# A change to a kernel

A Trainium2 kernel in raw Bass. Each change is traced through the code before it is run; then its result is given, and at the end why.

## The inputs

The reference program's inputs, by name, type and shape:

~~~text
x: float32 [128, 768]
src: int32 [2176]
dst: int32 [2176]
edge_attr_256: float32 [2176, 256]
L0_gnn_Wn: float32 [768, 768]
L0_gnn_bn: float32 [768]
L0_gnn_We: float32 [768, 256]
L0_gnn_be: float32 [768]
L0_gnn_W1: float32 [3, 768, 1536]
L0_gnn_b1: float32 [3, 768]
L0_gnn_ln_g: float32 [3, 768]
L0_gnn_ln_b: float32 [3, 768]
L0_gnn_W2: float32 [3, 768, 768]
L0_gnn_b2: float32 [3, 768]
L0_gnn_Wqkv: float32 [2304, 768]
L0_gnn_bqkv: float32 [2304]
L0_gnn_Wo: float32 [768, 768]
L0_gnn_bo: float32 [768]
L1_gnn_W: float32 [64, 64]
L1_gnn_attn_l: float32 [1, 12, 64]
L1_gnn_attn_r: float32 [1, 12, 64]
L1_gnn_W_res: float32 [64, 64]
L2_gnn_W1: float32 [768, 768]
L2_gnn_att_src1: float32 [768]
L2_gnn_att_dst1: float32 [768]
L2_gnn_b1: float32 [768]
L2_gnn_W2: float32 [768, 768]
L2_gnn_att_src2: float32 [768]
L2_gnn_att_dst2: float32 [768]
L2_gnn_b2: float32 [768]
L3_gnn_W1: float32 [768, 1024]
L3_gnn_a_src1: float32 [4, 256]
L3_gnn_a_dst1: float32 [4, 256]
L3_gnn_b1: float32 [1024]
L3_gnn_g1: float32 [1024]
L3_gnn_be1: float32 [1024]
L3_gnn_Wr1: float32 [768, 1024]
L3_gnn_br1: float32 [1024]
L3_gnn_W2: float32 [1024, 768]
L3_gnn_a_src2: float32 [1, 768]
L3_gnn_a_dst2: float32 [1, 768]
L3_gnn_b2: float32 [768]
L3_gnn_g2: float32 [768]
L3_gnn_be2: float32 [768]
L3_gnn_Wr2: float32 [1024, 768]
L3_gnn_br2: float32 [768]
~~~

## The kernel

This version passes the check below. Parts that the changes do not touch are left out, as marked.

~~~python
import concourse.bass as bass
from concourse import mybir
from contextlib import ExitStack
F32 = mybir.dt.float32
BF16 = mybir.dt.bfloat16
F32R = mybir.dt.float32r
I32 = mybir.dt.int32
ALU = mybir.AluOpType
ACT = mybir.ActivationFunctionType
AX = mybir.AxisListType
P = 128
D = 768
DE = 256
E = 2176
EC = E // P
KC = D // P
HALF = D // 2
HC = 3
LAYERS = 3
H0, DH = 8, 96
H1, O1 = 12, 64
H3, O3 = 4, 256
D3 = H3 * O3
K3 = D3 // P
SLOPE = 0.2
EPS = 1e-5
MASKED = -1e30
UNIT = 1536
REGION = 9
RING = 2 * REGION
# ... lines 31 to 37 stand in the diff
    return (0 if u < U_Q else u // REGION % 2) * REGION * UNIT + u % REGION * UNIT
LATE = [*range(U_V, U_V + 3), *range(U_WO, U_WO + 3), *range(U_G1, U_R1), *range(U_G2, U_END)]
def high_place(u):
    if U_V <= u < U_V + 3:
        return (u - U_V) * UNIT
    if U_WO <= u < U_WO + 3:
# ... lines 44 to 51 left out
ROWS = [
    [("bn", D)] + [("b1", LAYERS * D), ("b2", LAYERS * D)] + [("bo", D), ("c2b", D)],
    [("bqkv", 3 * D), ("g1b", D3), ("g2b", D), ("r2b", D), ("ln2b", D)],
]
ROW_BASE = [0, 32]
ROW_LEN = [sum(n for _, n in g) for g in ROWS]
ROW_COLS = [n // P for n in ROW_LEN]
# ... lines 59 to 65 left out
COL_LNB = COL_LNG + LAYERS * KC
COL_R1B = COL_LNB + LAYERS * KC
COLS = COL_R1B + K3
ATT_AT = {"c1": (0, 2 * D), "c2": (2 * D, 2 * D), "g1": (4 * D, 2 * D3), "g2": (4 * D + 2 * D3, 2 * D)}
CONV = {"c1": 0, "c2": 1, "g1": 2, "g2": 3}
W_START, W_WEIGHTS, W_HOTS, W_NORM, W_PROB, W_BLOCK, W_COPY, W_B1 = 8, 12, 8, 10, 4, 12, 2, 6
# ... lines 72 to 74 left out
def gnn_kernel(nc, x_in, src_in, dst_in, edge_in, stream_in, cols_in, rows_in, blk_in, blka_in, att_in, out):
    ctx = ExitStack()
    with ctx:
# ... lines 78 to 80 left out
        def sem(name):
            if name not in sems:
                sems[name] = ctx.enter_context(nc.semaphore(name))
            return sems[name]
        def sb_under(name, shape, parts):
            with nc.sbuf_tensor(name, shape, F32) as whole:
                pass
            return whole, [sb(*p) for p in parts]
# ... lines 89 to 94 left out
        row3 = sb("row3", [P, max(ROW_LEN)], BF16)
        ones3 = sb("ones3", [P, P], BF16)
        parts = sb("parts", [P, 3, sum(ROW_COLS)], BF16)
        cols = sb("cols", [P, COLS])
        lncol = sb("lncol", [P, 2 * KC])
        warm = sb("warm", [P, 512], BF16)
        ident = sb("ident", [P, P])
        identb = sb("identb", [P, P], BF16)
        onesf = sb("onesf", [P, P])
# ... lines 104 to 106 left out
        cnt = sb("cnt", [P, P])
        cnt_self = sb("cnt_self", [P, P])
        cntT = sb("cntT", [P, P])
        mixT = sb("mixT", [P, P])
        mask1 = sb("mask1", [P, 4, P], BF16)
        mask2 = sb("mask2", [P, 4, P], BF16)
        deg = sb("deg", [P, 1])
        degB = sb("degB", [P, P])
        x = sb("x", [P, D])
        nodes = sb("nodes", [P, D])
        actT = sb("actT", [P, KC, P])
        hidT = sb("hidT", [P, K3, P])
        norm = sb("norm", [P, D3])
        edge_sum = norm[:, 0:DE]
        edge_sumT = norm[:, DE:2 * DE].rearrange("p (k n) -> p k n", k=2)
# ... lines 122 to 133 left out
        blk = sb("blk", [P, 2 * O1])
        blka = sb("blka", [O1, 2 * O1 + 2 * H1])
        wlr = sb("wlr", [P, 2 * H1])
        RG = 2 * H1 * P + 4 * D + 4 * H0 * P - D
        with nc.sbuf_tensor("edge_parts", [P, EC * (2 * P + DE)], F32R) as edge_parts:
# ... lines 139 to 145 left out
        def part(at, n):
            return region[:, at:at + n]
        dst_hot = edge_parts[:, 0:EC * P].rearrange("p (k n) -> p k n", k=EC)
        src_edge = edge_parts[:, EC * P:EC * (2 * P + DE)].rearrange("p (k n) -> p k n", k=EC)
        E0 = (REGION - 3) * UNIT
        features = ring[:, E0:E0 + EC * DE].rearrange("p (k n) -> p k n", k=EC)
        features_low = lows_r[:, E0:E0 + EC * DE].rearrange("p (k n) -> p k n", k=EC)
        assert EC * DE <= 3 * UNIT
        TAIL = EC * (2 * P + DE)
        rows_f, rows_r = part(TAIL, sum(ROW_COLS)), part(TAIL + sum(ROW_COLS), sum(ROW_COLS))
        colf, maskf = part(TAIL + 2 * sum(ROW_COLS), P), part(TAIL + 2 * sum(ROW_COLS) + P, 2 * P)
        assert TAIL + 2 * sum(ROW_COLS) + 3 * P <= RG
        junk = [nodes[:, 0:HALF], nodes[:, HALF:D]]
        w_l = part(0, H1 * P).rearrange("p (h n) -> p h n", h=H1)
        w_r = part(H1 * P, H1 * P).rearrange("p (h n) -> p h n", h=H1)
        A0 = 2 * H1 * P
# ... lines 162 to 164 left out
        e12 = part(A0, H1 * P).rearrange("p (h n) -> p h n", h=H1)
        alphaT12 = part(A0 + H1 * P, H1 * P).rearrange("p (h n) -> p h n", h=H1)
# ... lines 167 to 176 left out
        bank = [ctx.enter_context(nc.psum_tensor(f"bank{i}", [P, 512], F32)) for i in range(8)]
        A, T, G = bank[0:4], bank[4:6], bank[6:8]
        NB = [G[0], G[1], A[0], A[1]]
        scratch = nc.dram_tensor("row_parts", [3, sum(ROW_LEN)], BF16).ap()
        block = ctx.enter_context(nc.Block())
        @block.sync
        def _(sp):
            def load(row, at, j):
                sp.dma_start(ring[:, at:at + UNIT],
                             stream_in[bass.ds(row, 1), :, :].rearrange("o p n -> (o p) n")
                             ).then_inc(sem(f"weights{j}_in"), 16)
            def load_edges(i):
                k = slice(EDGE_CUTS[i], EDGE_CUTS[i + 1])
                sp.dma_start(features[:, k, :], edge_in[:, k, :]).then_inc(sem(f"edges{i}_in"), 16)
# ... lines 191 to 227 stand in the diff
                           2 * l + 1 + (j // 3 if j < 6 else int(j > 6)))
                sp.nop(nofuse=True)
                sp.wait_ge(sem(f"weights{j}_in"), 16 * l + (32 if j < PRELUDE else 16))
                sp.nop(nofuse=True)
            with sp.Fori(0, LAYERS - 1) as l:
                for j in range(REGION):
                    layer_read(l, j)
                    load(l * REGION + (PRELUDE + REGION + j), j * UNIT, j)
            def follow(u):
                j = u % REGION
                sp.wait_ge(sem(f"weights{j}_in"), 16 * (u // REGION - (0 if j < PRELUDE else 1)))
                load(unit_index(u), place(u), j)
            for u in range(U_Q, U_V):
                layer_read(LAYERS - 1, u % REGION)
                load(unit_index(u), place(u), u % REGION)
            load_vectors("c2")
            for u in range(U_C1, U_C2):
                sp.wait_ge(sem(f"weights{u % REGION}_in"), 16 * (U_Q // REGION + (1 if u % REGION < PRELUDE else 0)))
                load(unit_index(u), place(u), u % REGION)
            for u in range(U_V, U_V + 3):
                layer_read(LAYERS - 1, u % REGION)
                load(unit_index(u), place(u), u % REGION)
            for u in range(U_C2, U_C2 + 3):
                follow(u)
            sp.wait_ge(sem("q_proj"), 2)
            for u in range(U_WO, U_WO + 3):
                follow(u)
            sp.wait_ge(sem("v_proj"), 2)
            for u in (*range(U_G1, U_G1 + 3), *range(U_G1 + 6, U_G1 + REGION)):
                follow(u)
            sp.wait_ge(sem("out_proj"), 2)
            for u in range(U_G1 + 3, U_G1 + 6):
                follow(u)
            sp.wait_ge(sem("b1_agg"), 2)
            load_vectors("g1")
            load_vectors("g2")
            sp.dma_start(gain2, att_in[:, GAIN2_AT:GAIN2_AT + D].partition_broadcast(P)).then_inc(sem("gain2_in"), 16)
            sp.wait_ge(sem("c1_proj"), 2)
            sp.wait_ge(sem("c1_watt"), 1)
            for u in range(U_R2 + 1, U_R2 + 3):
                follow(u)
            sp.wait_ge(sem("c2_proj"), 1)
            sp.wait_ge(sem("c2_watt"), 1)
            follow(U_R2 + 3)
            sp.wait_ge(sem("g1_proj"), 2)
            for u in range(U_G1 + REGION, U_R2 + 1):
                follow(u)
            for i in range(2):
                sp.wait_ge(sem("out_ready"), i + 1)
                sp.dma_start(out[:, i * HALF:(i + 1) * HALF], norm[:, i * HALF:(i + 1) * HALF]
                             ).then_inc(sem("out_stored"), 16)
            sp.wait_ge(sem("out_stored"), 32)
        @block.gpsimd
        def _(pool):
# ... lines 282 to 284 left out
            pool.memset(onesf[:, :], 1.0).then_inc(sem("constants"), 1)
# ... lines 286 to 300 left out
            pool.wait_ge(sem("edge_sums"), 1)
# ... lines 302 to 304 left out
            pool.wait_ge(sem("wlr"), 1)
# ... lines 306 to 315 left out
        def _(pe):
            def keep_warm(bank_, n):
                for _ in range(n):
                    pe.matmul(bank_[:, :], warm[:, 0:P], warm[:, :], start=True, stop=True)
            def arrived(u, j):
                pe.wait_ge(sem(f"weights{j}_in"), 16 * (u // REGION + (1 if j < PRELUDE else 0)))
            def add_row(dst, name, at, n, start=False, stop=True):
                g, off = ROW_AT[name]
                b = ROW_BASE[g]
                return pe.matmul(dst[:, 0:n], ones3[b:b + 3, :], row3[b:b + 3, bass.ds(at + off, n)],
                                 start=start, stop=stop)
            def products(u0, bank_, lhsT, chunks, half, w, ks, ready=None, stop=False):
                for k in ks:
                    b = (half * chunks + k) * w
                    u = u0 + b // UNIT
                    if b % UNIT == 0 or k == ks[0]:
                        arrived(u, u % REGION)
                    if ready is not None:
                        ready(k)
                    o = place(u) + b % UNIT
                    mm = pe.matmul(bank_[:, 0:w], lhsT[:, k, :], ring[:, o:o + w],
                                   start=(k == 0), stop=(stop and k == chunks - 1))
                return mm
            def project(u0, banks, lhsT, chunks, done, row=None, at=0, more=None, w=HALF, ready=None):
                for half in range(2):
                    mm = products(u0, banks[half], lhsT, chunks, half, w, range(chunks),
                                  ready if half == 0 else None, stop=row is None)
                    if row is not None:
                        mm = add_row(banks[half], row, at + half * w, w)
# ... lines 345 to 349 left out
            def late_products(u0, bank_, parts_, chunks, half, w, passes=("high", "low"), ready=None, ks=None,
                              stop=False):
                high, low = parts_
                ks = range(chunks) if ks is None else ks
                for which in passes:
                    for k in ks:
                        b = (half * chunks + k) * w
                        u = u0 + b // UNIT
                        wh, wl = high_place(u) + b % UNIT, place(u) + b % UNIT
                        if ready is not None:
                            ready(which, k)
                        if which == "high":
                            if (b % UNIT == 0 or k == ks[0]) and u in LATE:
                                pe.wait_ge(sem("late_low"), LATE.index(u) + 1)
                            elif b % UNIT == 0 or k == ks[0]:
                                layer_unit(LAYERS, u % REGION)
                            pe.matmul(bank_[:, 0:w], high[:, k, :], rounded(wh, w), start=(k == 0), stop=False)
                            mm = pe.matmul(bank_[:, 0:w], high[:, k, :], rounded(wl, w), start=False, stop=False)
                        else:
                            mm = pe.matmul(bank_[:, 0:w], low[:, k, :], rounded(wh, w), start=False,
                                           stop=(stop and k == chunks - 1))
                return mm
            def late_project(u0, banks, parts_, done, row, at, ready=None, more=None):
                for half in range(2):
                    late_products(u0, banks[half], parts_, KC, half, HALF, ready=ready if half == 0 else None)
                    add_row(banks[half], row, at + half * HALF, HALF).then_inc(sem(done), 1)
                    if more is not None:
                        more(half)
            def halves_of_actT(n):
                def ready(k):
                    if k % HC == 0:
                        pe.wait_ge(sem("actT"), n + k // HC)
                return ready
            def transposes(src, banks, done, per=HC, n=KC):
                for c in range(n):
                    mm = pe.transpose(banks[c // per][:, (c % per) * P:(c % per + 1) * P],
# ... lines 386 to 428 stand in the diff
                    o = place(U_WE) + k * D + c * P
                    mm = pe.matmul(A[2 + c // HC][:, (c % HC) * P:(c % HC + 1) * P], ring[:, o:o + P],
# ... lines 431 to 442 stand in the diff
                    ready()
                    if b % UNIT == 0 or k == 0:
                        layer_unit(l, b // UNIT)
                    pe.matmul(bank_[:, 0:HALF], high, highs_r[:, b:b + HALF],
                              start=(k == 0), stop=False)
                    pe.matmul(bank_[:, 0:HALF], high, lows_r[:, b:b + HALF],
                              start=False, stop=False)
                for k, (_, low, _, ready) in enumerate(xs):
                    b = b0 + k * HALF
                    ready()
                    pe.matmul(bank_[:, 0:HALF], low, highs_r[:, b:b + HALF],
                              start=False, stop=False)
                add_row(bank_, *bias).then_inc(sem(done), 1)
            def after(*waits):
                def ready():
                    for name, value in waits:
# ... lines 459 to 475 stand in the diff
                xs += [(agg_high[:, k, :], agg_low[:, k, :],
                        after(*([("agg_high", 2 * l + (1 + k // HC))] if k % HC == 0 else [])),
                        after(*([("agg_low", 2 * l + (1 + k // HC))] if k % HC == 0 else []))) for k in range(KC)]
                for half in range(2):
                    split_products(l, A[half], half * 2 * KC * HALF, xs, ("b1", l * D + half * HALF, HALF),
                                   "hidden_proj")
                keep_warm(A[2], W_NORM)
                for c in range(KC):
                    if c < 2:
                        pe.wait_ge(sem("hidden_norm_a"), 2 * l + (c + 1))
                    if c == HC:
                        pe.wait_ge(sem("hidden_norm_b"), l + 1)
                    pe.transpose(T[c // HC][:, (c % HC) * P:(c % HC + 1) * P], norm[:, c * P:(c + 1) * P],
                                 ident[:, :]).then_inc(sem("hidT_psum"), 1)
                xs = [(hid_high[:, k, :], hid_low[:, k, :],
                       after(("hid_high_a", HC * l + (k + 1)) if k < HC else ("hid_high_b", l + 1)),
                       after(("hid_low", 2 * l + (1 + k // HC)))) for k in range(KC)]
# ... lines 493 to 499 stand in the diff
                for c in range(HC):
                    cc = half * HC + c
                    mm = pe.transpose(T[half][:, c * P:(c + 1) * P], nodes[:, cc * P:(cc + 1) * P], ident[:, :])
                mm.then_inc(sem("actT_psum"), 1)
            late_project(U_Q, A[0:2], (act_high, act_low), "q_proj", "bqkv", 0,
                         lambda which, k: pe.wait_ge(sem("act_" + which), 2 * LAYERS + k // HC + 1)
                         if k % HC == 0 else None)
            project(U_K, A[2:4], actT, KC, "k_proj", "bqkv", D, ready=halves_of_actT(3))
            def head_transposes(src, banks, done):
                for h in range(H0):
                    mm = pe.transpose(banks[h // 4][0:DH, (h % 4) * P:(h % 4 + 1) * P],
                                      src[:, h * DH:(h + 1) * DH], ident[:, :])
# ... lines 512 to 519 left out
            late_project(U_V, G, (act_high, act_low), "v_proj", "bqkv", 2 * D, more=between)
# ... lines 521 to 528 left out
            for b in range(2):
                keep_warm(G[0], W_PROB)
                pe.wait_ge(sem("prob"), b + 1)
                for h in range(4 * b, 4 * b + 4):
                    mm = pe.transpose(T[b][:, (h % 4) * P:(h % 4 + 1) * P], prob[:, h, :], ident[:, :])
# ... lines 534 to 540 left out
            for half in range(2):
                pe.wait_ge(sem("attended"), half + 1)
                for c in range(HC):
                    cc = half * HC + c
                    mm = pe.transpose(G[half][:, c * P:(c + 1) * P], norm[:, cc * P:(cc + 1) * P], ident[:, :])
# ... lines 546 to 548 left out
            def x_transposes(n):
                keep_warm(G[0], W_BLOCK)
                for half in range(2):
                    pe.wait_ge(sem("x_ready"), 2 * n + half + 1)
                    for c in range(HC):
                        cc = half * HC + c
                        mm = pe.transpose(T[half][:, c * P:(c + 1) * P], x[:, cc * P:(cc + 1) * P], ident[:, :])
                    mm.then_inc(sem("actT_psum"), 1)
                keep_warm(G[0], W_COPY)
            x_transposes(0)
            pe.wait_ge(sem("actT"), 6)
# ... lines 560 to 563 left out
            for b in range(3):
                pe.matmul(EB[b][:, :], identb[:, :], mask1[:, :, :].rearrange("p h n -> p (h n)"),
                          start=True, stop=True)
                for h in range(4 * b, 4 * b + 4):
                    o = EB[b][:, (h % 4) * P:(h % 4 + 1) * P]
                    pe.matmul(o, w_l[:, h, :], actT[:, h // 2, :], start=False, stop=True, skip_group_check=True)
                    mm = pe.matmul(o, actT[:, h // 2, :], w_r[:, h, :], start=False, stop=True,
                                   skip_group_check=True)
# ... lines 572 to 620 left out
            def convolve(u0, banks, lhsT, name):
                products(u0, banks[0], lhsT, KC, 0, HALF, range(KC), stop=True).then_inc(sem(name + "_proj"), 1)
# ... lines 623 to 625 left out
                products(u0, banks[1], lhsT, KC, 1, HALF, [KC - 1], stop=True).then_inc(sem(name + "_proj"), 1)
                pe.wait_ge(sem("conv_alphaT"), CONV[name] + 1)
            x_transposes(1)
            pe.wait_ge(sem("actT"), 8)
# ... lines 630 to 640 left out
            for half in range(2):
# ... lines 642 to 644 left out
                add_row(A[half], "c2b", half * HALF, HALF).then_inc(sem("c2_agg"), 1)
            x_transposes(2)
            for half in range(2):
                late_products(U_G1, A[half], (act_high, act_low), KC, half, 512, stop=True, ready=None if half else (
                    lambda which, k: pe.wait_ge(sem("act_" + which), 2 * LAYERS + 3 + k // HC)
                    if k % HC == 0 else None)).then_inc(sem("g1_proj"), 1)
            pe.wait_ge(sem("actT"), 10)
# ... lines 652 to 668 left out
            for half in range(2):
                add_row(T[half], "g1b", half * 512, 512, start=True)
                pe.wait_ge(sem("conv_h"), 2 * CONV["g1"] + half + 1)
                for h in (2 * half, 2 * half + 1):
                    mm = pe.matmul(T[half][:, (h % 2) * O3:(h % 2 + 1) * O3], alphaT4[:, h, :],
                                   h_nat[:, h * O3:(h + 1) * O3], start=False, stop=True, skip_group_check=True)
                mm.then_inc(sem("g1_agg"), 1)
            keep_warm(A[0], W_NORM)
            for c in range(K3):
                if c % 4 == 0:
                    pe.wait_ge(sem("g1_norm"), c // 4 + 1)
                mm = pe.transpose(NB[c // 2][:, (c % 2) * P:(c % 2 + 1) * P], norm[:, c * P:(c + 1) * P],
                                  ident[:, :])
# ... lines 682 to 687 left out
            for half in range(2):
                late_products(U_G2, T[half], deep, K3, half, HALF, ["low"], stop=True, ready=None if half else (
# ... lines 690 to 693 left out
            def residual_rows(half):
                add_row(A[2 + half], "r2b", half * HALF, HALF, stop=False)
                add_row(A[2 + half], "ln2b", half * HALF, HALF).then_inc(sem("r2_proj"), 1)
            second_residual(0, ["high"])
            logits(G[0], 1, "g2")
            second_residual(0, ["low"])
            residual_rows(0)
            second_residual(1, ["high"], range(4))
            alpha_transposes(G[1], 1, "g2")
            second_residual(1, ["low"], range(4))
            pe.wait_ge(sem("conv_alphaT"), CONV["g2"] + 1)
            for i in range(2):
# ... lines 706 to 708 left out
                add_row(A[i], "g2b", i * HALF, HALF).then_inc(sem("g2_agg"), 1)
            second_residual(1, ["high", "low"], range(4, K3))
            residual_rows(1)
        @block.scalar
        def _(act):
            def copy_actT(n):
                for half in range(2):
                    act.wait_ge(sem("actT_psum"), n + half + 1)
                    act.copy(actT[:, half * HC:(half + 1) * HC, :].rearrange("p k n -> p (k n)"),
                             T[half][:, 0:HALF]).then_inc(sem("actT"), 1)
            def high_part(l, j):
                act.wait_ge(sem(f"weights{j}_in"), 16 * l + (32 if j < PRELUDE else 16))
# ... lines 721 to 742 stand in the diff
                    s = slice(half * HC, (half + 1) * HC)
                    act.wait_ge(sem("actT_psum"), 2 * l + (3 + half))
                    act.copy(act_high[:, s, :].rearrange("p k n -> p (k n)"), T[half][:, 0:HALF]
                             ).then_inc(sem("act_high"), 1)
                for half in range(2):
                    s = slice(half * HC, (half + 1) * HC)
                    act.wait_ge(sem("agg_full"), 2 * l + (half + 1))
                    act.copy(agg_high[:, s, :].rearrange("p k n -> p (k n)"),
                             agg_full[:, s, :].rearrange("p k n -> p (k n)")).then_inc(sem("agg_high"), 1)
                for j in range(3, REGION):
                    high_part(l, j)
                act.wait_ge(sem("hidden_proj"), 2 * l + 1)
                act.nop(nofuse=True)
                high_part(l + 1, 0)
                act.wait_ge(sem("ln_shift"), l + 1)
                act.activation(norm[:, HALF:D], A[1][:, 0:HALF], ACT.Identity, bias=mrs[:, 0:1],
                               scale=rstd[:, 0:1]).then_inc(sem("hidden_norm_b"), 1)
                act.wait_ge(sem("lncol"), 2 * l + 2)
                act.wait_ge(sem("hidT_psum"), KC * l + HC)
                for dst, done in ((hid_high, "hid_high_a"), (hidT, "hid_full")):
                    for c in range(HC):
                        act.activation(dst[:, c, :], T[0][:, c * P:(c + 1) * P], ACT.Relu,
                                       bias=lncol[:, KC + c:KC + c + 1], scale=lncol[:, c:c + 1]
                                       ).then_inc(sem(done), 1)
                for j in (1, 2):
                    high_part(l + 1, j)
            with act.Fori(0, LAYERS) as l:
                layer(l)
            def high_copies(n, banks, dst, src_ready, done):
                for half in range(2):
                    act.wait_ge(sem(src_ready), n + half + 1)
                    act.copy(dst[:, half * HC:(half + 1) * HC, :].rearrange("p k n -> p (k n)"),
                             banks[half][:, 0:HALF]).then_inc(sem(done), 1)
            def late_high(u):
                act.wait_ge(sem(f"weights{u % REGION}_in"), 16 * (u // REGION + (1 if u % REGION < PRELUDE else 0)))
                act.copy(rounded(high_place(u), UNIT), ring[:, place(u):place(u) + UNIT]
                         ).then_inc(sem("late_high"), 1)
            high_copies(2 * LAYERS + 2, T, act_high, "actT_psum", "act_high")
            copy_actT(2 * LAYERS + 2)
# ... lines 782 to 784 left out
            for half in range(2):
                act.wait_ge(sem("k_proj"), half + 1)
                act.copy(k_nat[:, half * HALF:(half + 1) * HALF], A[2 + half][:, 0:HALF]).then_inc(sem("k_nat"), 1)
            for u in range(U_WO, U_WO + 3):
                late_high(u)
            for b in range(2):
                act.wait_ge(sem("qT_psum"), b + 1)
                act.copy(qT[0:DH, 4 * b:4 * b + 4, :].rearrange("p h n -> p (h n)"), T[b][0:DH, :]
# ... lines 793 to 797 left out
            for half in range(2):
                act.wait_ge(sem("v_proj"), half + 1)
                act.copy(v_nat[:, half * HALF:(half + 1) * HALF], G[half][:, 0:HALF]).then_inc(sem("v_nat"), 1)
# ... lines 801 to 805 left out
            act.copy(probT[:, 0:4, :].rearrange("p h n -> p (h n)"), T[0][:, :]).then_inc(sem("probT"), 1)
            act.wait_ge(sem("probT_psum"), 2)
            act.copy(probT[:, 4:8, :].rearrange("p h n -> p (h n)"), T[1][:, :]).then_inc(sem("probT"), 1)
# ... lines 809 to 815 left out
            for b in range(3):
# ... lines 817 to 820 left out
                if b < 2:
                    act.wait_ge(sem("ft_psum"), b + 1)
                    act.copy(h_nat[:, b * HALF:(b + 1) * HALF], A[b][:, 0:HALF]).then_inc(sem("ft"), 1)
# ... lines 824 to 831 left out
            def copy_h(banks, w, half, name):
                act.wait_ge(sem(name + "_proj"), half + 1)
                act.copy(h_nat[:, half * w:(half + 1) * w], banks[half][:, 0:w]).then_inc(sem("conv_h"), 1)
# ... lines 835 to 852 left out
            copy_actT(2 * LAYERS + 6)
# ... lines 854 to 858 left out
            for c in range(HC):
                act.wait_ge(sem("c1_agg"), HC)
                act.activation(hidT[:, c, :], T[0][:, c * P:(c + 1) * P], ACT.Relu,
                               bias=cols[:, COL_C1B + c:COL_C1B + c + 1]).then_inc(sem("c1_outT_a"), 1)
# ... lines 863 to 868 left out
            high_copies(2 * LAYERS + 8, T, act_high, "actT_psum", "act_high")
            copy_actT(2 * LAYERS + 8)
# ... lines 871 to 881 left out
            for c in range(K3):
                if c % 2 == 0:
                    act.wait_ge(sem("g1_normT_psum"), c // 2 + 1)
                act.activation(hidT[:, c, :], NB[c // 2][:, (c % 2) * P:(c % 2 + 1) * P], ACT.Relu,
                               bias=cols[:, COL_G1B + c:COL_G1B + c + 1],
                               scale=cols[:, COL_G1G + c:COL_G1G + c + 1]).then_inc(sem("g1_relu"), 1)
# ... lines 888 to 895 left out
        def _(v):
            done = [0]
            def step(ins):
                done[0] = done[0] + 1
                ins.then_inc(sem("vector_step"), 1)
                v.wait_ge(sem("vector_step"), done[0])
# ... lines 902 to 907 stand in the diff
            cb = colf[:, :].unsqueeze(1).broadcast_to([P, EC, P])
            v.tensor_tensor(dst_hot, edge_f[:, EC:2 * EC].unsqueeze(2).broadcast_to([P, EC, P]), cb,
# ... lines 910 to 926 stand in the diff
                v.wait_ge(sem("weight_high"), REGION * l + (j + 1))
# ... lines 928 to 946 stand in the diff
            for i, m in enumerate((mask1, mask2)):
                v.tensor_copy(m[:, :, :], maskf[:, i * P:(i + 1) * P].unsqueeze(1).broadcast_to([P, 4, P])
                              ).then_inc(sem("masks"), 1)
            v.wait_ge(sem("blk_in"), 16)
            v.wait_ge(sem("bd_zero"), 1)
            for i in range(2):
# ... lines 953 to 960 stand in the diff
            for c in range(KC):
                if c % HC == 0:
                    v.wait_ge(sem("edge_proj"), c // HC + 1)
                ins = v.scalar_tensor_tensor(edge_term[:, c, :], degB[:, :], cols[:, COL_BE + c:COL_BE + c + 1],
                                             A[2 + c // HC][:, (c % HC) * P:(c % HC + 1) * P], ALU.mult, ALU.add)
            ins.then_inc(sem("edge_term"), 1)
            v.wait_ge(sem("edge_term"), 1)
            def row_variance():
                step(v.bn_aggr(mv[:, :], stats[:, :]))
                v.tensor_scalar(veps[:, :], mv[:, 1:2], EPS, None, ALU.add).then_inc(sem("ln_var"), 1)
# ... lines 971 to 973 left out
            def normalise(dst, src):
                return v.tensor_scalar(dst, src, mv[:, 0:1], rstd[:, 0:1], ALU.subtract, ALU.mult)
# ... lines 976 to 979 left out
            def low_copies(n, banks, high, low, high_ready, done):
                for half in range(2):
                    v.wait_ge(sem(high_ready), n + half + 1)
                    v.tensor_tensor(half_of(low, half), banks[half][:, 0:HALF], half_of(high, half).bitcast(F32),
                                    ALU.subtract).then_inc(sem(done), 1)
            def layer(l):
                v.tensor_copy(lncol[:, 0:KC], cols[:, bass.ds(l * KC + COL_LNG, KC)]).then_inc(sem("lncol"), 1)
                v.tensor_copy(lncol[:, KC:2 * KC], cols[:, bass.ds(l * KC + COL_LNB, KC)]).then_inc(sem("lncol"), 1)
                for half in range(2):
                    v.wait_ge(sem("agg_psum"), 2 * l + (half + 1))
                    v.tensor_tensor(half_of(agg_full, half), G[half][:, 0:HALF], half_of(edge_term, half), ALU.add
                                    ).then_inc(sem("agg_full"), 1)
                low_part(l, 2)
                for half in range(2):
                    v.wait_ge(sem("act_high"), 2 * l + (1 + half))
                    v.tensor_tensor(half_of(act_low, half), T[half][:, 0:HALF],
                                    half_of(act_high, half).bitcast(F32),
                                    ALU.subtract).then_inc(sem("act_low"), 1)
                for half in range(2):
                    v.wait_ge(sem("agg_high"), 2 * l + (half + 1))
                    v.tensor_tensor(half_of(agg_low, half), half_of(agg_full, half),
                                    half_of(agg_high, half).bitcast(F32), ALU.subtract).then_inc(sem("agg_low"), 1)
                for j in (3, 4, 5):
                    low_part(l, j)
                for half in range(2):
                    v.wait_ge(sem("hidden_proj"), 2 * l + (half + 1))
                    step(v.bn_stats(stats[:, 6 * half:6 * half + 6], A[half][:, 0:HALF]))
                    if half == 0:
                        low_part(l, 6)
                        low_part(l, 7)
                v.nop(nofuse=True)
                step(v.bn_aggr(mv[:, :], stats[:, :]))
                v.tensor_scalar(veps[:, :], mv[:, 1:2], EPS, None, ALU.add).then_inc(sem("ln_var"), 1)
# ... lines 1013 to 1019 left out
                for c in range(HC):
                    cc = HC + c
# ... lines 1022 to 1027 left out
                v.tensor_tensor(half_of(hid_low, 0), half_of(hidT, 0), half_of(hid_high, 0).bitcast(F32),
                                ALU.subtract).then_inc(sem("hid_low"), 1)
# ... lines 1030 to 1034 left out
                for half in range(2):
# ... lines 1036 to 1038 left out
                    v.tensor_tensor(nh, A[2 + half][:, 0:HALF], nh, ALU.add).then_inc(sem("nodes"), 1)
            LINKS = 4
            at = done[0]
# ... lines 1042 to 1050 left out
            def weigh(name, u0, blocks=range(2 * KC)):
                v.wait_ge(sem(name + "_att_in"), 16)
                for b in blocks:
# ... lines 1054 to 1058 left out
                    at = place(u) + b * HALF % UNIT
# ... lines 1060 to 1069 left out
                v.tensor_tensor(watt[name][:, :, 0:DST + 1:DST].rearrange("p k i -> p i k"), wpart[:, :, 0, :],
                                wpart[:, :, 1, :], ALU.add).then_inc(sem(name + "_watt"), 1)
                v.wait_ge(sem(name + "_watt"), 1)
            low_part(LAYERS, 2)
            v.wait_ge(sem("actT"), 4)
            low_copies(2 * LAYERS, T, act_high, act_low, "act_high", "act_low")
            v.wait_ge(sem("nodes"), 2 * LAYERS + 2)
            step(v.tensor_tensor(x[:, :], x[:, :], nodes[:, :], ALU.add))
            v.wait_ge(sem("actT_psum"), 2 * LAYERS + 4)
# ... lines 1079 to 1098 left out
            for b in range(2):
# ... lines 1100 to 1102 left out
                v.tensor_tensor(prob[:, 4 * b:4 * b + 4, :], sc,
                                small[:, 16 + 4 * b:20 + 4 * b].unsqueeze(2).broadcast_to([P, 4, P]),
                                ALU.subtract).then_inc(sem("score_shift"), 1)
# ... lines 1106 to 1162 left out
            def attention(heads, name, guard, in_logits=(), in_exponentials=()):
# ... lines 1164 to 1170 left out
                else:
                    ins = v.tensor_tensor(diag4[:, :, :], ident[:, :].unsqueeze(1).broadcast_to([P, heads, P]),
# ... lines 1173 to 1179 left out
                v.tensor_reduce(small[:, 8:8 + heads], e, AX.X, ALU.max, negate=True).then_inc(sem("conv_max"), 1)
# ... lines 1181 to 1195 left out
            def terms_of(heads, name, w):
                v.wait_ge(sem(name + "_att_in"), 16)
                o = 2 * w // heads if heads > 1 else w
                for half in range(2):
                    v.wait_ge(sem("conv_h"), 2 * CONV[name] + half + 1)
                    for i in range(2):
                        for h in range(w // o):
                            at = half * (w // o) + h
# ... lines 1204 to 1214 left out
            for c in range(HC):
                cc = HC + c
# ... lines 1217 to 1223 left out
            v.wait_ge(sem("actT"), 10)
# ... lines 1225 to 1243 left out
            for half in range(2):
# ... lines 1245 to 1248 left out
                v.tensor_tensor(deep_low[:, 4 * half:4 * half + 4, :].rearrange("p k n -> p (k n)"),
                                norm[:, half * 512:(half + 1) * 512],
                                deep_high[:, 4 * half:4 * half + 4, :].rearrange("p k n -> p (k n)").bitcast(F32),
                                ALU.subtract).then_inc(sem("deep_low"), 1)
# ... lines 1253 to 1266 left out
            for half in range(2):
                s = slice(half * HALF, (half + 1) * HALF)
                ins = v.scalar_tensor_tensor(norm[:, s], A[half][:, 0:HALF], mv[:, 0:1], gain2[:, s],
                                             ALU.subtract, ALU.mult)
            step(ins)
            v.wait_ge(sem("ln_rstd"), LAYERS + 5)
# ... lines 1273 to 1282 left out
def _np_inputs(inputs):
# ... lines 1284 to 1301 left out
    cols = np.concatenate([columns(a[n]) for n in ("L0_gnn_be", "L2_gnn_b1", "L3_gnn_g1", "L3_gnn_be1",
# ... lines 1303 to 1310 left out
    blk = np.concatenate([wt, wt], axis=0)
    blka = np.concatenate([W, W, a["L1_gnn_attn_l"][0].T, a["L1_gnn_attn_r"][0].T], axis=1)
# ... lines 1313 to 1331 left out
~~~

## The check

Each version is built for the chip and then run in the instruction-level simulator with its race detector on. The run must end, and the outputs must be finite and agree with the reference within bounds. A version can fail by a data race, a semaphore race, a deadlock, NaN or inf, wrong values, a read of memory that it has not written, or a refusal by the build. The simulator fills memory that was never written with NaN and refuses most reads of bytes that still belong to an earlier tile.

## Change 1, to the kernel above

~~~diff
--- before.py
+++ after.py
@@ -31,7 +31,8 @@
 U_WN, U_WE, U_LAYER, U_Q, U_K, U_V, U_WO, U_C1, U_C2 = 0, 3, 9, 36, 39, 42, 45, 48, 51
 U_G1, U_R1, U_G2, U_R2, U_END = 54, 58, 62, 66, 70
 PRELUDE = 4
-EDGE_CUTS = [0, EC // 2, EC]
+EDGE_CUTS = [0, 6, 12, EC]
+EDGE_PARTS = len(EDGE_CUTS) - 1
 def place(u):
     if u < PRELUDE:
         return (RING - PRELUDE + u) * UNIT
@@ -191,37 +192,25 @@
             def load_vectors(name):
                 at, n = ATT_AT[name]
                 sp.dma_start(att[name], att_in[:, at:at + n].partition_broadcast(P)).then_inc(sem(name + "_att_in"), 16)
+            sp.dma_start(x[:, :], x_in).then_inc(sem("x_in"), 16)
+            load(0, place(0), 0)
             sp.dma_start(edge_idx[:, EC:2 * EC], dst_in).then_inc(sem("dst_in"), 16)
             sp.dma_start(edge_idx[:, 0:EC], src_in).then_inc(sem("src_in"), 16)
-            sp.dma_start(x[:, :], x_in).then_inc(sem("x_in"), 16)
-            load_edges(0)
-            load(0, place(0), 0)
-            sp.dma_start(rows_f, rows_in).then_inc(sem("rows_in"), 16)
-            load_edges(1)
             load(1, place(1), 1)
-            sp.wait_ge(sem("row_parts"), 1)
-            at = col = 0
-            for g in range(2):
-                for j in range(3):
-                    sp.dma_start(scratch[j, at:at + ROW_LEN[g]].rearrange("(p c) -> p c", c=ROW_COLS[g]),
-                                 parts[:, j, col:col + ROW_COLS[g]]).then_inc(sem("row_scratch"), 16)
-                at += ROW_LEN[g]
-                col += ROW_COLS[g]
             load(2, place(2), 2)
-            sp.wait_ge(sem("row_scratch"), 96)
-            for g in range(2):
-                sp.dma_start(row3[ROW_BASE[g]:ROW_BASE[g] + 3, 0:ROW_LEN[g]],
-                             scratch[:, g * ROW_LEN[0]:g * ROW_LEN[0] + ROW_LEN[g]]).then_inc(sem("rows_ready"), 16)
-            load(3, place(3), 3)
-            sp.dma_start(cols[:, :], cols_in).then_inc(sem("cols_in"), 16)
-            sp.dma_start(blka[:, :], blka_in).then_inc(sem("blka_in"), 16)
-            sp.dma_start(blk[:, :], blk_in).then_inc(sem("blk_in"), 16)
+            for i in range(EDGE_PARTS):
+                load_edges(i)
             for j in range(REGION):
                 if j < PRELUDE:
                     sp.wait_ge(sem(f"weights{j}_in"), 16)
                 if j == REGION - 3:
                     sp.wait_ge(sem("edge_sums"), 1)
                 load(PRELUDE + j, j * UNIT, j)
+                if j == 0:
+                    load(3, place(3), 3)
+                    sp.dma_start(cols[:, :], cols_in).then_inc(sem("cols_in"), 16)
+                    sp.dma_start(blka[:, :], blka_in).then_inc(sem("blka_in"), 16)
+                    sp.dma_start(blk[:, :], blk_in).then_inc(sem("blk_in"), 16)
             load_vectors("c1")
             def layer_read(l, j):
                 sp.wait_ge(sem("hidden_proj" if j < 6 else "update_proj"),
@@ -386,43 +375,70 @@
                                       src[:, c * P:(c + 1) * P], ident[:, :])
                     if c % per == per - 1:
                         mm.then_inc(sem(done), 1)
+            def edge_counts():
+                for k in range(EC):
+                    mm = pe.matmul(A[2][:, 0:P], dst_hot[:, k, :], src_edge[:, k, 0:P], start=(k == 0), stop=True,
+                                   skip_group_check=True)
+                mm.then_inc(sem("cnt_psum"), 1)
             def edge_sums(i, low=False):
                 for k in range(EDGE_CUTS[i], EDGE_CUTS[i + 1]):
-                    o, moving = (P, features_low) if low else (0, src_edge)
-                    mm = pe.matmul(G[0][:, o:P + DE], dst_hot[:, k, :], moving[:, k, :],
+                    mm = pe.matmul(A[2][:, P:P + DE], dst_hot[:, k, :],
+                                   features_low[:, k, :] if low else src_edge[:, k, P:P + DE],
                                    start=(k == 0 and not low), stop=True, skip_group_check=True)
                 return mm
+            def edge_highs(i):
+                pe.wait_ge(sem("features_high"), i + 1)
+                edge_sums(i)
+            def edge_lows(i):
+                pe.wait_ge(sem("features_low"), i + 1)
+                return edge_sums(i, low=True)
             pe.wait_ge(sem("warm"), 1)
             keep_warm(A[3], W_START)
             pe.wait_ge(sem("x_in"), 16)
             pe.wait_ge(sem("ident"), 1)
             transposes(x, T, "actT_psum")
             keep_warm(A[3], W_WEIGHTS)
-            products(U_WN, A[0], actT, KC, 0, HALF, range(4), halves_of_actT(1))
-            keep_warm(A[3], W_HOTS)
-            for i in range(2):
-                pe.wait_ge(sem("one_hots"), 2)
-                pe.wait_ge(sem("features_high"), i + 1)
-                edge_sums(i)
-            for i in range(2):
-                pe.wait_ge(sem("features_low"), i + 1)
-                mm = edge_sums(i, low=True)
-            mm.then_inc(sem("edge_sums"), 1)
-            products(U_WN, A[0], actT, KC, 0, HALF, range(4, KC))
             pe.wait_ge(sem("constants"), 2)
-            pe.wait_ge(sem("rows_ready"), 32)
-            add_row(A[0], "bn", 0, HALF).then_inc(sem("node_proj"), 1)
+            for half in range(2):
+                products(U_WN, A[half], actT, KC, half, HALF, range(KC), None if half else halves_of_actT(1))
+            for half in range(2):
+                pe.wait_ge(sem("rows_ready"), 32)
+                add_row(A[half], "bn", half * HALF, HALF).then_inc(sem("node_proj"), 1)
+            pe.wait_ge(sem("one_hots"), 2)
+            edge_counts()
+            edge_highs(0)
+            edge_highs(1)
+            edge_lows(0)
             pe.wait_ge(sem("cnt"), 1)
-            pe.transpose(T[0][:, 0:P], cnt[:, :], ident[:, :]).then_inc(sem("graph_T"), 1)
+            pe.transpose(A[3][:, P:2 * P], cnt[:, :], ident[:, :]).then_inc(sem("graph_T"), 1)
+            edge_lows(1)
+            edge_highs(2)
+            pe.wait_ge(sem("cntT"), 1)
+            pe.matmul(A[3][:, 0:P], onesf[:, :], cntT[:, :], start=True, stop=True).then_inc(sem("deg_rows"), 1)
+            pe.wait_ge(sem("blka_in"), 16)
+            pe.matmul(A[3][:, 2 * P:2 * P + 2 * H1], blka[:, 0:P], blka[:, P:P + 2 * H1], start=True, stop=True
+                      ).then_inc(sem("wlr_psum"), 1)
+            edge_lows(2).then_inc(sem("edge_sums"), 1)
+            def fronts(l):
+                for half in range(2):
+                    pe.wait_ge(sem("nodes"), 2 * l + (half + 1))
+                    for c in range(HC):
+                        cc = half * HC + c
+                        mm = pe.transpose(T[half][:, c * P:(c + 1) * P], nodes[:, cc * P:(cc + 1) * P], ident[:, :])
+                    mm.then_inc(sem("actT_psum"), 1)
+                    for c in range(HC):
+                        cc = half * HC + c
+                        mm = pe.matmul(G[half][:, c * P:(c + 1) * P], nodes[:, cc * P:(cc + 1) * P], mixT[:, :],
+                                       start=True, stop=True)
+                    mm.then_inc(sem("agg_psum"), 1)
+            pe.wait_ge(sem("mixT"), 1)
+            fronts(0)
             pe.wait_ge(sem("edge_sum"), 1)
-            pe.transpose(T[1][:, 0:P], edge_sum[:, 0:P], ident[:, :])
-            pe.transpose(T[1][:, P:2 * P], edge_sum[:, P:2 * P], ident[:, :]).then_inc(sem("graph_T"), 1)
-            products(U_WN, A[1], actT, KC, 1, HALF, range(KC))
-            add_row(A[1], "bn", HALF, HALF).then_inc(sem("node_proj"), 1)
-            pe.wait_ge(sem("cntT"), 1)
-            pe.wait_ge(sem("nodes"), 1)
-            pe.matmul(A[0][:, 0:P], onesf[:, :], cntT[:, :], start=True, stop=True).then_inc(sem("deg_rows"), 1)
+            pe.transpose(A[1][:, 0:P], edge_sum[:, 0:P], ident[:, :])
+            pe.transpose(A[1][:, P:2 * P], edge_sum[:, P:2 * P], ident[:, :]).then_inc(sem("graph_T"), 1)
             pe.wait_ge(sem("edge_sumT"), 1)
+            pe.wait_ge(sem("degB"), 1)
+            pe.wait_ge(sem("wlr"), 1)
             arrived(U_WE, U_WE)
             for c in range(KC):
                 for k in range(2):
@@ -431,12 +447,6 @@
                                    edge_sumT[:, k, :], start=(k == 0), stop=(k == 1))
                 if c % HC == HC - 1:
                     mm.then_inc(sem("edge_proj"), 1)
-            pe.wait_ge(sem("blka_in"), 16)
-            pe.wait_ge(sem("degB"), 1)
-            pe.matmul(A[0][:, 0:2 * H1], blka[:, 0:P], blka[:, P:P + 2 * H1], start=True, stop=True
-                      ).then_inc(sem("wlr_psum"), 1)
-            pe.wait_ge(sem("mixT"), 1)
-            pe.wait_ge(sem("wlr"), 1)
             def split_products(l, bank_, b0, xs, bias, done):
                 for k, (high, _, ready, _) in enumerate(xs):
                     b = b0 + k * HALF
@@ -459,17 +469,6 @@
                         pe.wait_ge(sem(name), value)
                 return ready
             def layer(l):
-                for half in range(2):
-                    pe.wait_ge(sem("nodes"), 2 * l + (half + 1))
-                    for c in range(HC):
-                        cc = half * HC + c
-                        mm = pe.transpose(T[half][:, c * P:(c + 1) * P], nodes[:, cc * P:(cc + 1) * P], ident[:, :])
-                    mm.then_inc(sem("actT_psum"), 1)
-                    for c in range(HC):
-                        cc = half * HC + c
-                        mm = pe.matmul(G[half][:, c * P:(c + 1) * P], nodes[:, cc * P:(cc + 1) * P], mixT[:, :],
-                                       start=True, stop=True)
-                    mm.then_inc(sem("agg_psum"), 1)
                 xs = [(act_high[:, k, :], act_low[:, k, :],
                        after(*([("act_high", 2 * l + (1 + k // HC))] if k % HC == 0 else [])),
                        after(*([("act_low", 2 * l + (1 + k // HC))] if k % HC == 0 else []))) for k in range(KC)]
@@ -493,7 +492,9 @@
                 for half in range(2):
                     split_products(l, A[2 + half], (2 * 2 * KC + half * KC) * HALF, xs,
                                    ("b2", l * D + half * HALF, HALF), "update_proj")
-            with pe.Fori(0, LAYERS) as l:
+            layer(0)
+            with pe.Fori(1, LAYERS) as l:
+                fronts(l)
                 layer(l)
             for half in range(2):
                 pe.wait_ge(sem("nodes"), 2 * LAYERS + half + 1)
@@ -721,22 +722,34 @@
                 act.nop(nofuse=True)
                 u = slice(j * UNIT, (j + 1) * UNIT)
                 act.copy(highs_r[:, u], ring[:, u]).then_inc(sem("weight_high"), 1)
+            act.dma_start(rows_f, rows_in).then_inc(sem("rows_in"), 16)
             copy_actT(0)
-            for i in range(2):
+            act.wait_ge(sem("row_parts"), 1)
+            at = col = 0
+            for g in range(2):
+                act.dma_start(scratch[:, at:at + ROW_LEN[g]].rearrange("j (p c) -> p j c", c=ROW_COLS[g]),
+                              parts[:, :, col:col + ROW_COLS[g]]).then_inc(sem("row_scratch"), 16)
+                at += ROW_LEN[g]
+                col += ROW_COLS[g]
+            act.wait_ge(sem("row_scratch"), 32)
+            for g in range(2):
+                act.dma_start(row3[ROW_BASE[g]:ROW_BASE[g] + 3, 0:ROW_LEN[g]],
+                              scratch[:, g * ROW_LEN[0]:g * ROW_LEN[0] + ROW_LEN[g]]).then_inc(sem("rows_ready"), 16)
+            for i in range(EDGE_PARTS):
                 k = slice(EDGE_CUTS[i], EDGE_CUTS[i + 1])
                 act.wait_ge(sem(f"edges{i}_in"), 16)
                 act.copy(src_edge[:, k, P:P + DE], features[:, k, :]).then_inc(sem("features_high"), 1)
-            act.wait_ge(sem("cnt"), 1)
-            act.copy(edge_sum[:, :], G[0][:, P:P + DE]).then_inc(sem("edge_sum"), 1)
+            high_part(0, 0)
+            act.wait_ge(sem("deg_rows"), 1)
+            act.copy(degB[:, :], A[3][:, 0:P]).then_inc(sem("degB"), 1)
+            act.wait_ge(sem("wlr_psum"), 1)
+            act.copy(wlr[:, :], A[3][:, 2 * P:2 * P + 2 * H1]).then_inc(sem("wlr"), 1)
+            act.wait_ge(sem("edge_sums"), 1)
+            act.copy(edge_sum[:, :], A[2][:, P:P + DE]).then_inc(sem("edge_sum"), 1)
             act.wait_ge(sem("graph_T"), 2)
-            act.copy(edge_sumT[:, :, :].rearrange("p k n -> p (k n)"), T[1][:, 0:2 * P]
+            act.copy(edge_sumT[:, :, :].rearrange("p k n -> p (k n)"), A[1][:, 0:2 * P]
                      ).then_inc(sem("edge_sumT"), 1)
-            high_part(0, 0)
             high_part(0, 1)
-            act.wait_ge(sem("deg_rows"), 1)
-            act.copy(degB[:, :], A[0][:, 0:P]).then_inc(sem("degB"), 1)
-            act.wait_ge(sem("wlr_psum"), 1)
-            act.copy(wlr[:, :], A[0][:, 0:2 * H1]).then_inc(sem("wlr"), 1)
             high_part(0, 2)
             def layer(l):
                 for half in range(2):
@@ -902,6 +915,12 @@
             v.wait_ge(sem("iotas"), 2)
             v.tensor_scalar(ident[:, :], iota_i[:, 0:P], 0.0, None, ALU.is_equal).then_inc(sem("ident"), 1)
             step(v.tensor_copy(colf[:, :], iota_i[:, P:2 * P]))
+            v.wait_ge(sem("rows_in"), 16)
+            step(v.tensor_copy(parts[:, 0, :], rows_f[:, :]))
+            step(v.tensor_tensor(rows_r[:, :], rows_f[:, :], parts[:, 0, :], ALU.subtract))
+            step(v.tensor_copy(parts[:, 1, :], rows_r[:, :]))
+            step(v.tensor_tensor(rows_f[:, :], rows_r[:, :], parts[:, 1, :], ALU.subtract))
+            v.tensor_copy(parts[:, 2, :], rows_f[:, :]).then_inc(sem("row_parts"), 1)
             v.wait_ge(sem("src_in"), 16)
             v.wait_ge(sem("dst_in"), 16)
             step(v.tensor_copy(edge_f[:, :], edge_idx[:, :]))
@@ -910,17 +929,6 @@
                             ALU.is_equal).then_inc(sem("one_hots"), 1)
             v.tensor_tensor(src_edge[:, :, 0:P], edge_f[:, 0:EC].unsqueeze(2).broadcast_to([P, EC, P]), cb,
                             ALU.is_equal).then_inc(sem("one_hots"), 1)
-            v.wait_ge(sem("rows_in"), 16)
-            step(v.tensor_copy(parts[:, 0, :], rows_f[:, :]))
-            step(v.tensor_tensor(rows_r[:, :], rows_f[:, :], parts[:, 0, :], ALU.subtract))
-            step(v.tensor_copy(parts[:, 1, :], rows_r[:, :]))
-            step(v.tensor_tensor(rows_f[:, :], rows_r[:, :], parts[:, 1, :], ALU.subtract))
-            v.tensor_copy(parts[:, 2, :], rows_f[:, :]).then_inc(sem("row_parts"), 1)
-            for i in range(2):
-                k = slice(EDGE_CUTS[i], EDGE_CUTS[i + 1])
-                v.wait_ge(sem("features_high"), i + 1)
-                v.tensor_tensor(features_low[:, k, :], features[:, k, :], src_edge[:, k, P:P + DE].bitcast(F32),
-                                ALU.subtract).then_inc(sem("features_low"), 1)
             v.wait_ge(sem("ident"), 1)
             v.tensor_copy(identb[:, :], ident[:, :]).then_inc(sem("identb"), 1)
             def low_part(l, j):
@@ -928,19 +936,29 @@
                 u = slice(j * UNIT, (j + 1) * UNIT)
                 v.tensor_tensor(lows_r[:, u], ring[:, u], highs_r[:, u].bitcast(F32), ALU.subtract
                                 ).then_inc(sem("weight_low"), 1)
-            v.wait_ge(sem("edge_sums"), 1)
-            v.tensor_copy(cnt[:, :], G[0][:, 0:P]).then_inc(sem("cnt"), 1)
-            v.wait_ge(sem("cnt"), 1)
-            step(v.tensor_reduce(deg[:, :], cnt[:, :], AX.X, ALU.add))
+            def feature_low(i):
+                k = slice(EDGE_CUTS[i], EDGE_CUTS[i + 1])
+                v.wait_ge(sem("features_high"), i + 1)
+                v.tensor_tensor(features_low[:, k, :], features[:, k, :], src_edge[:, k, P:P + DE].bitcast(F32),
+                                ALU.subtract).then_inc(sem("features_low"), 1)
             def copy_nodes(half):
                 v.wait_ge(sem("node_proj"), half + 1)
                 v.tensor_copy(nodes[:, half * HALF:(half + 1) * HALF], A[half][:, 0:HALF]).then_inc(sem("nodes"), 1)
+            feature_low(0)
             copy_nodes(0)
+            copy_nodes(1)
+            v.wait_ge(sem("cnt_psum"), 1)
+            v.tensor_copy(cnt[:, :], A[2][:, 0:P]).then_inc(sem("cnt"), 1)
+            feature_low(1)
+            v.wait_ge(sem("cnt"), 1)
+            step(v.tensor_reduce(deg[:, :], cnt[:, :], AX.X, ALU.add))
             v.wait_ge(sem("graph_T"), 1)
-            v.tensor_copy(cntT[:, :], T[0][:, 0:P]).then_inc(sem("cntT"), 1)
+            v.tensor_copy(cntT[:, :], A[3][:, P:2 * P]).then_inc(sem("cntT"), 1)
             v.wait_ge(sem("cntT"), 1)
+            feature_low(2)
             v.scalar_tensor_tensor(mixT[:, :], ident[:, :], deg[:, 0:1], cntT[:, :], ALU.mult, ALU.add
                                    ).then_inc(sem("mixT"), 1)
+            low_part(0, 0)
             step(v.tensor_tensor(cnt_self[:, :], cnt[:, :], ident[:, :], ALU.add))
             step(v.tensor_scalar(maskf[:, 0:P], cnt[:, :], 0.5, MASKED, ALU.is_lt, ALU.mult))
             step(v.tensor_scalar(maskf[:, P:2 * P], cnt_self[:, :], 0.5, MASKED, ALU.is_lt, ALU.mult))
@@ -953,8 +971,6 @@
                 for q in range(2):
                     v.tensor_copy(bd[q * O1:(q + 1) * O1, i * P + q * O1:i * P + (q + 1) * O1],
                                   blk[q * O1:(q + 1) * O1, i * O1:(i + 1) * O1]).then_inc(sem("bd"), 1)
-            copy_nodes(1)
-            low_part(0, 0)
             low_part(0, 1)
             v.wait_ge(sem("cols_in"), 16)
             v.wait_ge(sem("degB"), 1)
~~~

### Trace

1. Hunks in order.
- `EDGE_CUTS` becomes [0, 6, 12, 17]; `EDGE_PARTS` is 3.
- SP: reordered loads, three edge loads, and `rows_in`, `row_scratch` and `rows_ready` transfers removed. Unit 3, `cols`, `blka` and `blk` move inside `j == 0`.
- PE prologue: counts and feature sums move from G[0] to A[2]. The `cnt` transpose, degree rows and wlr go to A[3], and the edge_sum transposes to A[1]. `fronts(0)` runs before the edge projection.
- PE loop: `layer(0)` is peeled and `Fori(1, LAYERS)` calls `fronts(l)`.
- ACT: issues the row DMAs, makes three feature copies, and moves `high_part(0, 0)`, degB and wlr earlier.
- DVE: row parts first, feature lows interleaved, cnt read from A[2], cntT read from A[3].

2. Do the three edge parts cover every block? The slices are 0:6, 6:12 and 12:17, or 6+6+5 = 17 = EC. PE calls highs 0, 1, 2 and lows 0, 1, 2; ACT raises `features_high` to 3 and DVE raises `features_low` to 3. The loads use separate semaphores `edges0_in` to `edges2_in`. Coverage is complete.

3. Row path. ACT issues rows_f, and DVE waits `rows_in` 16 before its splits and raises `row_parts`. ACT then issues two scratch writes (2 × 16 = 32), waits for 32, issues two row3 loads, and PE waits 32 on `rows_ready`. The old six writes gave 96. Each wait demands the full total, so the Trainium skill's warning about partial DMA counts on a shared semaphore does not bite. `scratch[:, at:...]` viewed as `p j c` matches `parts[:, :, col:...]`; the partition is dim 0 on the SBUF side. Closed.

4. Does the new order lock? PE needs `actT` from ACT, and ACT's `copy_actT(0)` precedes its `row_parts` wait. DVE forms ident before waiting on `rows_in`. PE raises node_proj twice, then the counts raise `cnt_psum`. DVE runs `feature_low(0)`, both node copies and cnt. PE's `edge_lows(0)` needs `features_low` 1, already produced. PE then waits cnt and transposes (graph_T 1); DVE's `feature_low(1)` needs only ACT's second copy. cntT follows, PE runs deg_rows, and blka was loaded in trip j = 0. `feature_low(2)` follows cntT on DVE, so `edge_lows(2)` can finish and `edge_sums` reaches 1. SP blocks on that at j = 6 only, after units 0 to 5 and unit 3. ACT's `high_part(0, 0)` needs weights0_in at 32, from j = 0. No cycle appears.

5. Prelude semaphores: SP waits weights0_in 16 before its second increment; load(3) is issued in j = 0 and its wait comes at j = 3. `arrived(3, 3)` waits 16 on weights3_in. The node product reads 12 chunks of 384, which is units 0 to 2. Closed.

6. Features occupy ring units 6 to 8; reload waits on `edge_sums`, which follows the last features_low reads through PE's wait on 3. `high_part(0, 0)` and `low_part(0, 0)` touch unit 0 of highs_r and lows_r, whereas features_low begins at unit 6. The highs_r declaration is among left-out lines, so no overlap with edge_parts is claimed.

7. Accumulation in A[2]. `edge_counts` starts at k = 0 in columns 0:128 and finishes. `edge_highs(0)` issues `start` in columns 128:384. By the Trainium skill's PSUM page, this clears the bits of the whole 2 KiB bank but no data, so the finished counts survive. Later highs and lows add into columns whose bits are set. The arithmetic holds.

8. Who reads A[2] meanwhile? PE raises `cnt_psum` with the last count matmul, and its next instructions are `edge_highs(0)` and `edge_highs(1)`, then `edge_lows(0)`, all writing A[2][:, 128:384]. `pe.wait_ge(sem("cnt"), 1)` stands only after them. DVE runs `v.wait_ge(sem("cnt_psum"), 1)` and `v.tensor_copy(cnt[:, :], A[2][:, 0:P])`. Does another wait hold PE back? `edge_highs(0)` waits features_high 1; DVE had already met that in `feature_low(0)`, ahead of its cnt copy. `edge_highs(1)` waits features_high 2, which ACT raises without reference to cnt. `edge_lows(0)` waits features_low 1, also raised before the copy. Nothing orders PE's 12 + 6 matmuls against the DVE read.

9. Bytes are disjoint: 0:512 of the bank for counts, 512:1536 for sums, on all 128 partitions. Does that excuse it? The Trainium skill's PSUM page says a TensorE write and a VectorE read of one bank and quadrant at the same time raise `PSUM_COLLISION`, disjoint columns included. Both accesses become ready on the same event, so overlap is close to unavoidable. The removed code read G[0] only after `edge_sums`, when PE had finished that bank.

10. A[3] next. The transpose fills columns P:2P, DVE copies cntT, and PE waits cntT before deg_rows: closed. After deg_rows PE waits only `blka_in`, then writes wlr into A[3][:, 2P:2P+24], while ACT's `act.copy(degB[:, :], A[3][:, 0:P])` is released by deg_rows. The old code had `pe.wait_ge(sem("degB"), 1)` before the wlr matmul; it now stands later, before the edge projection. This is a second unordered pair in one bank, though ACT may arrive late.

11. Remaining banks. A[1] for the edge_sum transposes follows `fronts(0)`, which waits nodes 2, so DVE's copy of A[1] has ended. T is free because the products waited for both actT halves. ACT reads edge_sum from A[2] after `edge_sums` and DVE's cnt read lies before it. The edge projection waits degB, wlr and edge_sumT before writing A[2] and A[3]. These close.

12. Peeling: fronts(0), layer(0), then l = 1 and 2 give nodes waits 1–2, 3–4, 5–6 as before, in the same PE order per layer.

13. The forecast rests on step 8: PE writes the bank that DVE is reading, with no wait between, on essentially every schedule. The pair in step 10 is the less certain second fault. Values, counts and progress otherwise hold. A data race in the form of a PSUM bank conflict is expected first; the remaining doubt is whether the detector judges by bank or by bytes.

Verdict before the run: it fails with a data race (chance of passing: 24 in 100).

### Result

The version failed with a data race.

~~~text
PsumBankConflict: PSUM bank conflict (core 0): DVE READ(bank2) and the earlier PE WRITE(bank2) both use PSUM bank 2, partitions 0-31, and nothing orders them: the earlier instruction is PE instruction #75 and engine DVE is only synchronized with PE instructions through #57.
Prior Instruction I-456 :  PE Matmult out=[dt.float32@bank2_set+128:[[512, 128], [1, 256]]] in=[dt.float32r@lows_set+10496:[[13824, 128], [1, 256]], dt.float32r@edge_parts_set+640:[[8704, 128], [1, 128]]] start_tensor_calc=False stop_tensor_calc=True tile_size=(128, 128) tile_position=(0, 0) 
Current Instruction I-2025 : DVE TensorCopy wait:S[cnt_psum]>=1 out=[dt.float32@cnt_set:[[128, 128], [1, 128]]] in=[dt.float32@bank2_set:[[512, 128], [1, 128]]]  update:S[cnt]++1
~~~

## Trying a fix

Step 8 found this: bank2 is A[2], PE Matmult I-456 is an `edge_lows` product at column 128, and DVE TensorCopy I-2025 reads the counts. Counts need their own bank; G[0] is idle until `fronts(0)`. Step 10's A[3] pair needs degB's wait before the wlr matmul.

~~~diff
--- before.py
+++ after.py
@@ -378,5 +378,5 @@
             def edge_counts():
                 for k in range(EC):
-                    mm = pe.matmul(A[2][:, 0:P], dst_hot[:, k, :], src_edge[:, k, 0:P], start=(k == 0), stop=True,
+                    mm = pe.matmul(G[0][:, 0:P], dst_hot[:, k, :], src_edge[:, k, 0:P], start=(k == 0), stop=True,
                                    skip_group_check=True)
                 mm.then_inc(sem("cnt_psum"), 1)
@@ -417,4 +417,5 @@
             pe.matmul(A[3][:, 0:P], onesf[:, :], cntT[:, :], start=True, stop=True).then_inc(sem("deg_rows"), 1)
             pe.wait_ge(sem("blka_in"), 16)
+            pe.wait_ge(sem("degB"), 1)
             pe.matmul(A[3][:, 2 * P:2 * P + 2 * H1], blka[:, 0:P], blka[:, P:P + 2 * H1], start=True, stop=True
                       ).then_inc(sem("wlr_psum"), 1)
@@ -438,5 +439,4 @@
             pe.transpose(A[1][:, P:2 * P], edge_sum[:, P:2 * P], ident[:, :]).then_inc(sem("graph_T"), 1)
             pe.wait_ge(sem("edge_sumT"), 1)
-            pe.wait_ge(sem("degB"), 1)
             pe.wait_ge(sem("wlr"), 1)
             arrived(U_WE, U_WE)
@@ -949,5 +949,5 @@
             copy_nodes(1)
             v.wait_ge(sem("cnt_psum"), 1)
-            v.tensor_copy(cnt[:, :], A[2][:, 0:P]).then_inc(sem("cnt"), 1)
+            v.tensor_copy(cnt[:, :], G[0][:, 0:P]).then_inc(sem("cnt"), 1)
             feature_low(1)
             v.wait_ge(sem("cnt"), 1)
~~~

PE fills G[0] before `cnt_psum` and waits `cnt` before `fronts(0)` writes it again, so the DVE read is closed. The A[2] sums keep their own `start`. Waiting for degB earlier adds no cycle: ACT needs only its third feature copy, weights0_in at 32 and deg_rows first, none dependent on wlr. The remaining risk is a fault hidden by the first, likely in left-out Pool or buffer lines. Chance of passing: 83 in 100.

The patched version passed the check.

The pass bears out the patch as a whole in the simulator; it was not run on a chip. No run tested either half alone, so the need for the earlier degB wait rests on the code. The counts did not strictly need a bank of their own: a PE wait for `cnt` ahead of `edge_highs(0)` would also have ordered the read, but it would have held those matmuls behind DVE's copy. The patch cures the fault and keeps the change's order, but PE now holds the wlr matmul and `edge_lows(2)` until ACT's degB copy, which stands behind `high_part(0, 0)`. Writing wlr to `A[0][:, 0:2 * H1]`, as before the change, would let the degB wait stay before the edge projection; this was not run.

## Why change 1 failed

The deciding rule is stated by the message and the Trainium skill's PSUM page alike: two engines on one bank and quadrant need an order, even at disjoint columns. In the first kernel counts and sums also shared a bank, but DVE waited for `edge_sums`, after every such matmul. The same rule covers step 10's pair, which the first kernel guarded with the degB wait.

A chip would be harmed where the accesses overlap: the page gives `PSUM_COLLISION` and wrong read data.

The trace in hindsight. The forecast was right. Step 8 decided it, and step 9's byte ranges recount correctly. The result settles the doubt in step 13: the checker judges by bank.

Step 4 mixes two numberings in "after units 0 to 5 and unit 3": by j = 6 SP has issued stream rows 0 to 3 and, in trips 0 to 5, rows 4 to 9, which go to ring slots 0 to 5. The no-lock finding stands.

Step 10's second fault, degB's read against the wlr matmul in `A[3]`, was real in the code but not reported. The patched version closes it with the degB wait ahead of that matmul. Step 6 left the `highs_r` overlap open, on left-out lines.

To carry over. When a change releases a PSUM read earlier, on a semaphore raised midway through a bank's use, list every later matmul into that bank and quadrant before PE waits for the reader; disjoint columns do not separate them.
